# Six attention layers over two batches with state scan and gating

A Trainium2 kernel in raw Bass, and a series of changes to it. Each change is traced through the code, then its result is given.

The kernel builds one list, `SCHED`, and each engine walks it in order, acting on the item kinds it owns. TensorE projects, scores and sums values; ACT takes exponentials and moves projections; DVE normalises and adds residuals; Pool splits keys into bfloat16 parts, masks and takes powers; SP moves operands through DRAM scratch. Three PSUM banks rotate under `bank_full` and `bank_free`, while the score tiles of `step` alternate over two `st_ps` tensors, exponentials over three `probs_e` buffers and masked ones over two `probs_m` buffers. Counting semaphores such as `exp_done`, `values_done`, `masked`, `keys_split`, `chain_s` and `side_s` order the engines. Pool's `own` helper also makes Pool wait for its own previous instruction.

## The inputs

The reference program's inputs, by name, type and shape:

~~~text
x: float32 [2, 256, 128]
ctx_1024: float32 [2, 512, 128]
itok_BxS2_4_31999: int32 [2, 512]
ctxb_2048x64: float32 [2, 512, 64]
mask_BxS2_bf1: bool [2, 512]
L0_xattn_qkv_w: float32 [384, 128]
L0_xattn_qkv_b: float32 [384]
L0_xattn_self_out_w: float32 [128, 128]
L0_xattn_self_out_b: float32 [128]
L0_xattn_q_w: float32 [128, 128]
L0_xattn_q_b: float32 [128]
L0_xattn_kv_w: float32 [256, 128]
L0_xattn_kv_b: float32 [256]
L0_xattn_cross_out_w: float32 [128, 128]
L0_xattn_cross_out_b: float32 [128]
L0_xattn_w12: float32 [1024, 128]
L0_xattn_b12: float32 [1024]
L0_xattn_w3: float32 [128, 512]
L0_xattn_b3: float32 [128]
L0_xattn_ln1_g: float32 [128]
L0_xattn_ln1_b: float32 [128]
L0_xattn_ln2_g: float32 [128]
L0_xattn_ln2_b: float32 [128]
L0_xattn_ln3_g: float32 [128]
L0_xattn_ln3_b: float32 [128]
L1_xattn_A: float32 [64, 64]
L1_xattn_Bmat: float32 [128, 64]
L1_xattn_Cmat: float32 [64, 128]
L1_xattn_W_in: float32 [128, 128]
L1_xattn_b_in: float32 [128]
L1_xattn_W_qkv: float32 [384, 128]
L1_xattn_b_qkv: float32 [384]
L1_xattn_W_o: float32 [128, 128]
L1_xattn_b_o: float32 [128]
L1_xattn_W_prog: float32 [128, 64]
L1_xattn_b_prog: float32 [128]
L1_xattn_g1: float32 [128]
L1_xattn_beta1: float32 [128]
L1_xattn_g2: float32 [128]
L1_xattn_beta2: float32 [128]
L2_xattn_sa_wq: float32 [128, 128]
L2_xattn_sa_bq: float32 [128]
L2_xattn_sa_wk: float32 [128, 128]
L2_xattn_sa_bk: float32 [128]
L2_xattn_sa_wv: float32 [128, 128]
L2_xattn_sa_bv: float32 [128]
L2_xattn_sa_g: float32 [128]
L2_xattn_sa_b: float32 [128]
L2_xattn_ca_wq: float32 [128, 128]
L2_xattn_ca_bq: float32 [128]
L2_xattn_ca_wk: float32 [128, 128]
L2_xattn_ca_bk: float32 [128]
L2_xattn_ca_wv: float32 [128, 128]
L2_xattn_ca_bv: float32 [128]
L2_xattn_ca_g: float32 [128]
L2_xattn_ca_b: float32 [128]
L2_xattn_ffn_w1: float32 [128, 128]
L2_xattn_ffn_b1: float32 [128]
L2_xattn_ffn_w2: float32 [128, 128]
L2_xattn_ffn_b2: float32 [128]
L2_xattn_ffn_g: float32 [128]
L2_xattn_ffn_b: float32 [128]
L3_xattn_Wq: float32 [128, 128]
L3_xattn_Wk: float32 [128, 128]
L3_xattn_Wv: float32 [128, 128]
L3_xattn_Wo: float32 [128, 128]
L3_xattn_g_q: float32 [128]
L3_xattn_g_c: float32 [128]
L3_xattn_g_out: float32 [128]
~~~

## The kernel

This version passes the check below. Parts that the changes do not touch are left out, as marked.

~~~python
from contextlib import ExitStack
import numpy as np
import concourse.bass as bass
from concourse import mybir
ALU = mybir.AluOpType
ACT = mybir.ActivationFunctionType
AX_X = mybir.AxisListType.X
F32 = mybir.dt.float32
BF16 = mybir.dt.bfloat16
U8 = mybir.dt.uint8
B, T, D = 2, 256, 128
S2 = 512
QT = T // 128
S_STATE, P_PROG, F_FF = 64, 64, 512
BIG = 1e30
PARTS = 3
TERMS = 6
Q_TERM = [0, 0, 0, 1, 1, 2]
K_TERM = [0, 1, 2, 0, 1, 0]
HEADS = [16, 16, 8, 16, 16, 16]
KEYS = [T, S2, S2, T, S2, S2]
SA0, CA0, CA1, SA2, CA2, CA3 = range(6)
SCALE = [8 ** -0.5, 8 ** -0.5, 0.25, 1.0 / 16.0, 1.0, 8 ** -0.5]
UNITS = [(layer, b) for layer in range(6) for b in range(B)]
W_COLS = {}
# ... lines 26 to 33 left out
W_TOTAL = _at
W_FIRST = 384
COLS = ["bq0", "bk0", "bq1", "bk1", "bq2", "bk2", "bq3", "bk3", "bq4", "bk4", "g_ln1", "b_ln1", "g_ln2", "b_ln2",
        "g_x1", "b_x1", "g_x2", "b_x2", "b_in", "g_sa", "b_sa", "g_ca", "b_ca", "b_f1", "g_q", "g_c"] + \
       [f"b12_{i}" for i in range(8)]
COL = {n: i for i, n in enumerate(COLS)}
ROWS = ["bv0", "bo0", "bv1", "bo1", "b3", "bv2", "bo2", "bprog", "bv3", "bv4", "bf2"]
ROW = {n: i for i, n in enumerate(ROWS)}
TOKS = ["g_ln1", "b_ln1", "g_ln2", "b_ln2", "g_ln3", "b_ln3", "g_sa", "b_sa", "g_ca", "b_ca", "g_ffn", "b_ffn", "g_out"]
TOK = {n: i for i, n in enumerate(TOKS)}
def bf16_parts(x):
    parts = []
    x = np.float32(x)
    for _ in range(PARTS):
        p = np.float32((np.array(x, np.float32).view(np.uint32) & np.uint32(0xFFFF0000)).view(np.float32))
        if p != 0:
            parts.append(float(p))
        x = np.float32(x - p)
    return parts
SLOPES = (2.0 ** (-8.0 * np.arange(1, 17, dtype=np.float32) / 16)).astype(np.float32)
SLOPE_PARTS = [(h, p) for h in range(16) for p in bf16_parts(SLOPES[h])]
SLOPE_OF = [[n for n, (hh, _) in enumerate(SLOPE_PARTS) if hh == h] for h in range(16)]
GROUPS = [(u, g) for u, (layer, _) in enumerate(UNITS) for g in range(HEADS[layer] // 4)]
GROUP_AT = {ug: gi for gi, ug in enumerate(GROUPS)}
STEPS = [(gi, kt) for gi, (u, _) in enumerate(GROUPS) for kt in range(KEYS[UNITS[u][0]] // 128)]
STEP_AT = {s: n for n, s in enumerate(STEPS)}
LAG = 2
RING = 3
def last_step(u):
    return max(n for n, (gi, _) in enumerate(STEPS) if GROUPS[gi][0] == u) + 1
def tiles(gi):
    n = S2 // KEYS[UNITS[GROUPS[gi][0]][0]]
    return [(qt, j, n) for qt in range(QT) for j in range(0, 4, n)]
def chain(u):
# ... lines 68 to 70 left out
    query = [("qproj", nxt), ("qsplit", nxt), ("qstore", nxt), ("qload", nxt)]
    if layer == SA0:
        return [("attnT", u), ("oproj", u)] + norm("a") + [("nT", u, "a"), ("tok", u, "a")] + query
    if layer == CA0:
# ... lines 75 to 77 left out
    if layer == CA1:
        return [("attnT", u), ("oproj", u)] + norm("a") + [("nT", u, "a"), ("win", u), ("uproj", u)]
    if layer == SA2:
        return [("zstore", u), ("zload", u), ("zadd", u)] + norm("a") + [("nT", u, "a"), ("tok", u, "a")] + query
    if layer == CA2:
# ... lines 83 to 85 left out
def keys_values(u):
    return [("kproj", u), ("ksplit", u), ("kstore", u), ("kload", u), ("vproj", u)]
def context(u):
    return [("cnorm", u), ("cT", u)] + keys_values(u)
def interleave(*lists):
    placed = [((i + 0.5) / len(x), n, i, item) for n, x in enumerate(lists) for i, item in enumerate(x)]
    return [p[3] for p in sorted(placed, key=lambda p: p[:3])]
def schedule():
    out = []
    for u in (0, 1):
        out += [("qproj", u), ("qsplit", u), ("kproj", u), ("ksplit", u), ("qstore", u), ("kstore", u), ("vproj", u), ("qload", u), ("kload", u)]
    waiting = {}
    ends = {u: GROUP_AT[(u, HEADS[UNITS[u][0]] // 4 - 1)] for u in range(len(UNITS))}
    starts = {u: GROUP_AT[(u, 0)] for u in range(len(UNITS))}
    scan_at = starts[2 * SA2]
    extra = {starts[0]: keys_values(2), starts[1]: [("ctxstats",)] + keys_values(3),
             starts[2]: context(4) + [("mod1",), ("mod2",)], starts[3]: context(5),
             starts[4] + 1: keys_values(8), starts[5] + 1: keys_values(9),
             starts[7]: [("maskprep",), ("flag",)], starts[7] + 1: [("kones",)] + context(10), starts[8]: context(11)}
    n_slots = len(GROUPS)
    for slot in range(n_slots + LAG):
        if slot == scan_at:
            rest = [x for gi in range(slot - LAG, slot) for x in steps_of(gi) + [("finish", gi)]]
            out += interleave(rest, waiting.pop(2 * CA1)) + chain(2 * CA1 + 1)
            out += [("scan",)]
            for b in range(B):
                u = 2 * SA2 + b
                out += [("ssm", b), ("xT", b), ("qproj", u), ("qsplit", u), ("kproj", u), ("ksplit", u), ("qstore", u), ("kstore", u),
                        ("vproj", u), ("qload", u), ("kload", u)]
        a = [("scores", slot, i) for i in range(len(tiles(slot)))] if slot < n_slots else []
        m = [("shift", slot - 1)] if 0 < slot <= n_slots and slot != scan_at else []
        gb = slot - LAG
        bs = steps_of(gb) if gb >= 0 and not (scan_at - LAG <= gb < scan_at) else []
        if bs:
            bs = bs + [("finish", gb)]
        if slot == scan_at:
            bs = []
# ... lines 123 to 146 left out
def steps_of(gi):
    n_kt = KEYS[UNITS[GROUPS[gi][0]][0]] // 128
    out = []
    for kt in range(n_kt):
        out.append(("step", STEP_AT[(gi, kt)]))
        if kt:
            out.append(("values", STEP_AT[(gi, kt - 1)]))
    return out + [("values", STEP_AT[(gi, n_kt - 1)])]
SCHED = schedule()
IN_RING = {"scores", "shift", "finish", "attnT", "oproj", "nT", "qproj", "kproj", "vproj", "glu", "ffout", "relu",
           "win", "uproj", "ssm", "xT", "cT", "mod1", "mod2", "flag"}
BANK = {}
_uses = [0] * RING
# ... lines 160 to 165 left out
IN_CHAIN = {"stats", "pow", "norm", "tokd", "qsplit", "zadd", "outmul"}
CHAIN = {}
# ... lines 168 to 173 left out
SIDE = {}
_n = [0] * B
for _i in SCHED:
    if _i[0] == "tok":
        _b = UNITS[_i[1]][1]
        _n[_b] += 1
        SIDE[_i] = _n[_b]
KSPLITS = [i[1] for i in SCHED if i[0] == "ksplit"]
CNORMS = [i[1] for i in SCHED if i[0] == "cnorm"]
NORM_COLS = {(SA0, "a"): ("g_ln1", "b_ln1"), (CA0, "a"): ("g_ln2", "b_ln2"), (CA0, "c"): ("g_x1", "b_x1"),
             (CA1, "a"): ("g_x2", "b_x2"), (SA2, "a"): ("g_sa", "b_sa"), (CA2, "a"): ("g_ca", "b_ca"),
             (CA2, "c"): ("g_q", None)}
NORM_TOKS = {(SA0, "a"): ("g_ln1", "b_ln1"), (CA0, "a"): ("g_ln2", "b_ln2"), (CA0, "b"): ("g_ln3", "b_ln3"),
             (SA2, "a"): ("g_sa", "b_sa"), (CA2, "a"): ("g_ca", "b_ca"), (CA2, "b"): ("g_ffn", "b_ffn")}
RMS = {(CA2, "c"), (CA3, "a")}
FROM_X = {(CA0, "c"), (CA1, "a"), (CA2, "c")}
EPS = {True: 1e-6, False: 1e-5}
def build_program(nc, x_tok, x_t, ctx_tok, ctx_t, probs, mask, w, cols, rows, toks, ident, dist, slopes, tri, qones, out):
    with ExitStack() as stack:
        def sb(name, shape, dt=F32):
            return stack.enter_context(nc.sbuf_tensor(name, shape, dt))
        def sem(name):
            return stack.enter_context(nc.semaphore(name))
# ... lines 197 to 211 left out
        flag_row = sb("flag_row", [1, B])
        flag = sb("flag", [128, B])
        pmean = sb("pmean", [P_PROG, B])
        modrow = sb("modrow", [1, B, 128])
# ... lines 216 to 218 left out
        slope_sb = k_odd[0][:, 8 * S2:8 * S2 + len(SLOPE_PARTS) * 128].rearrange("p (n c) -> p n c", c=128)
        v_self = [sb(f"v_self{b}", [128, 2 * 16 * 16]) for b in range(B)]
        v_even = [sb(f"v_even{b}", [128, 4 * 16 * 16]) for b in range(B)]
        v_odd = [sb(f"v_odd{b}", [128, 4 * 16 * 16]) for b in range(B)]
# ... lines 223 to 230 left out
        X = [sb(f"X{b}", [128, QT, D]) for b in range(B)]
# ... lines 232 to 234 left out
        XT = [sb(f"XT{b}", [128, T]) for b in range(B)]
# ... lines 236 to 254 left out
        cT = sb("cT", [128, S2])
        hT = sb("hT", [128, 4, T])
        mrow = w_sb[0:1, 0:B * S2 // 2].bitcast(BF16).rearrange("p (b t) -> p b t", b=B)
        UT = w_sb[0:S_STATE, 1024:1024 + T * B].rearrange("p (t b) -> p t b", b=B)
        G = w_sb[0:S_STATE, 1536:1536 + T * B].rearrange("p (t b) -> p t b", b=B)
        ring = [stack.enter_context(nc.psum_tensor(f"ring{k}", [128, 512], F32)) for k in range(RING)]
        st_ps = [stack.enter_context(nc.psum_tensor(f"st_ps{i}", [128, 1024], F32)) for i in range(2)]
        o_ps = stack.enter_context(nc.psum_tensor("o_ps", [128, 512], F32))
        scan_ps = st_ps[0][0:S_STATE, 0:512]
        q_dram = [nc.dram_tensor(f"q_scratch{u}", (128, PARTS, T), BF16).ap() for u in range(12)]
        k_dram = [nc.dram_tensor(f"k_scratch{u}", (128, PARTS, KEYS[UNITS[u][0]]), BF16).ap() for u in range(12)]
        z_dram = {u: nc.dram_tensor(f"z_scratch{u}", (16, T, 8), F32).ap() for u in range(12) if UNITS[u][0] in (SA2, CA2)}
        in_first = sem("in_first")
        in_const = sem("in_const")
        in_ctx = sem("in_ctx")
        in_rest = sem("in_rest")
        consts_set = sem("consts_set")
        idb_done = sem("idb_done")
        kones_set = sem("kones_set")
        ones_cleared = sem("ones_cleared")
        bank_full = [sem(f"bank_full{k}") for k in range(RING)]
        bank_free = [sem(f"bank_free{k}") for k in range(RING)]
        chain_s = [sem(f"chain{b}") for b in range(B)]
        side_s = [sem(f"side{b}") for b in range(B)]
        dve_step = sem("dve_step")
        pool_step = sem("pool_step")
        q_stored = [sem(f"q_stored{u}") for u in range(12)]
        q_landed = [sem(f"q_landed{u}") for u in range(12)]
        k_stored = [sem(f"k_stored{u}") for u in range(12)]
        k_landed = [sem(f"k_landed{u}") for u in range(12)]
        z_stored = {u: sem(f"z_stored{u}") for u in z_dram}
        z_landed = {u: sem(f"z_landed{u}") for u in z_dram}
        keys_split = sem("keys_split")
        shift_ready = sem("shift_ready")
        shift_landed = [sem(f"shift_landed{i}") for i in range(4)]
        st_full = sem("st_full")
        exp_done = sem("exp_done")
        masked = sem("masked")
        values_done = sem("values_done")
        o_taken = sem("o_taken")
        gate_done = sem("gate_done")
        cstats_done = sem("cstats_done")
        crs_done = sem("crs_done")
        cn_done = sem("cn_done")
        mask_done = sem("mask_done")
# ... lines 300 to 304 left out
        def W(name, k=128):
            at, n = W_COLS[name]
            return w_sb[0:k, at:at + n]
        def C(name):
            return col_sb[:, COL[name]:COL[name] + 1]
        def v_pack(u):
            layer, b = UNITS[u]
            t = (v_self if layer in (SA0, SA2) else v_even if layer in (CA0, CA2) else v_odd)[b]
            return t[:, :].rearrange("p (t h c) -> p t h c", h=HEADS[layer], c=16 if HEADS[layer] == 16 else 32)
        def base(u):
            return 64 if UNITS[u][0] in (SA0, SA2) else 0
        def k_rows(u, first, end):
            layer, b = UNITS[u]
            return (k_odd if layer in (CA1, CA3) else k_even)[b][base(u) + first:base(u) + end, :]
        def q_rows(u, first, end):
            return q_pack[UNITS[u][1]][base(u) + first:base(u) + end, :]
        def head_dim(u):
            return D // HEADS[UNITS[u][0]]
        def term_rows(u):
            return TERMS * head_dim(u) + (UNITS[u][0] == CA3)
        def claim(e, key):
            k, n = BANK[key]
            if n:
                e.wait_ge(bank_free[k], n)
            return ring[k]
        def filled(e, key):
            k, n = BANK[key]
            e.wait_ge(bank_full[k], n + 1)
            return ring[k]
        def taken(e, key):
            k, n = BANK[key]
            e.wait_ge(bank_free[k], n + 1)
        def full(key):
            return bank_full[BANK[key][0]]
        def free(key):
            return bank_free[BANK[key][0]]
        def chained(e, key):
            e.wait_ge(chain_s[UNITS[key[1]][1]], CHAIN[key])
        def source_ready(e, u):
            layer, b = UNITS[u]
            if layer == SA0:
                e.wait_ge(in_first, 64)
            elif layer == SA2:
                taken(e, ("xT", b))
            else:
                taken(e, ("nT", u - 2, {CA0: "a", CA1: "c", CA2: "a", CA3: "c"}[layer]))
        def query_source(u):
            layer, b = UNITS[u]
            return xT_in[:, b, :] if layer == SA0 else XT[b][:, :]
        def key_source(e, u):
            layer, b = UNITS[u]
            if layer in (SA0, SA2):
                source_ready(e, u)
                return query_source(u)
            if layer in (CA0, CA2):
                e.wait_ge(in_ctx, 16)
                return ctxT_sb[:, b, :]
            taken(e, ("cT", u))
            return cT[:, :]
        block = stack.enter_context(nc.Block())
        @block.sync
        def _(sp):
# ... lines 367 to 382 left out
            for item in SCHED:
                kind = item[0]
                if kind == "qstore":
                    u = item[1]
                    chained(sp, ("qsplit", u))
                    sp.dma_start(q_dram[u], qp[UNITS[u][1]][:, :, :]).then_inc(q_stored[u], 16)
                elif kind == "kstore":
                    u = item[1]
                    n, i = KEYS[UNITS[u][0]], KSPLITS.index(u)
                    sp.wait_ge(keys_split, i + 1)
                    sp.dma_start(k_dram[u], kp[i % 2][:, :, 0:n]).then_inc(k_stored[u], 16)
                elif kind == "qload":
# ... lines 395 to 404 left out
                elif kind == "kload":
# ... lines 406 to 408 left out
                    sp.wait_ge(k_stored[u], 16)
                    if layer in (SA0, CA0, CA1):
                        sp.wait_ge(pool_step, POOL_SETUP)
                    if layer == CA2:
                        sp.wait_ge(st_full, last_step(2 * CA0 + b))
                    if layer == CA3:
                        sp.wait_ge(kones_set, 2)
# ... lines 416 to 443 left out
                elif kind == "outstore":
                    u = item[1]
                    b = UNITS[u][1]
                    chained(sp, ("outmul", u))
                    sp.dma_start(out[b].rearrange("(t p) d -> p t d", p=128), nrm[b][:, :, :]).then_inc(out_landed, 16)
            sp.wait_ge(out_landed, 16 * B)
        @block.tensor
        def _(pe):
            pe.wait_ge(consts_set, 3)
            def bias_row(dst, name, start):
                pe.matmul(dst, ones_row[:, 0:dst.shape[0]], row_sb[:, ROW[name], :], start=start, stop=False)
            def turn(key, src):
                dst = claim(pe, key)
                for qt in range(QT):
                    last = nc.tensor.transpose(dst[:, qt * 128:(qt + 1) * 128], src[:, qt, :], id_sb[:, :])
                last.then_inc(full(key), 1)
            def scores(gi, i):
# ... lines 461 to 464 left out
                if g == 0 and i == 0:
                    pe.wait_ge(q_landed[u], 16 * (TERMS + (layer == CA3)))
                    pe.wait_ge(k_landed[u], 16 * (TERMS + (layer == CA3)))
                    if layer == SA0:
                        pe.wait_ge(in_const, 48)
                dst = claim(pe, ("scores", gi, i))
                for j in range(n):
                    h = 4 * g + j0 + j
                    to = dst[:, j * n_keys:(j + 1) * n_keys]
                    last = nc.tensor.matmul(to, q_rows(u, 0, rows_n)[:, h * T + qt * 128:h * T + (qt + 1) * 128],
                                            k_rows(u, 0, rows_n)[:, h * n_keys:(h + 1) * n_keys], start=True, stop=(layer != SA0))
                    if layer == SA0:
                        for p in SLOPE_OF[h]:
                            last = nc.tensor.matmul(to, slope_sb[:, p, :], dist_sb[:, qt, :], start=False, stop=(p == SLOPE_OF[h][-1]))
                last.then_inc(full(("scores", gi, i)), 1)
            def shift(gi):
                dst = claim(pe, ("shift", gi))
                pe.wait_ge(shift_ready, gi + 1)
                for qt in range(QT):
                    last = nc.tensor.transpose(dst[0:8, qt * 64:(qt + 1) * 64].bitcast(BF16),
                                               shift_p[gi % 2][:, qt, :, :].rearrange("p a h -> p (a h)"), idb_sb[:, :])
                last.then_inc(full(("shift", gi)), 1)
            def step(n):
# ... lines 488 to 496 left out
                for j in range(4):
                    h = 4 * g + j
                    to = dst[:, j * T:(j + 1) * T]
                    last = nc.tensor.matmul(to, k_rows(u, 0, rows_n)[:, h * n_keys + kt * 128:h * n_keys + (kt + 1) * 128],
                                            q_rows(u, 0, rows_n)[:, h * T:(h + 1) * T], start=True, stop=(layer != SA0))
                    if layer == SA0:
                        for p in SLOPE_OF[h]:
                            last = nc.tensor.matmul(to, slope_sb[:, p, :], dist_sb[:, kt, :], start=False, stop=(p == SLOPE_OF[h][-1]))
                last.then_inc(st_full, 1)
            def values(n):
                gi, kt = STEPS[n]
                u, g = GROUPS[gi]
                layer, b = UNITS[u]
                v = v_pack(u)
                wide = v.shape[3]
                last_kt = KEYS[layer] // 128 - 1
                pe.wait_ge(exp_done, n + 1)
                if kt == 0:
                    if g == 0:
                        taken(pe, ("vproj", u))
                        if layer == SA2:
                            pe.wait_ge(ones_cleared, b + 1)
                    if gi:
                        pe.wait_ge(o_taken, gi)
                e = probs_e[n % 3]
                if layer == SA2:
                    for j in range(4):
                        to = o_ps[32 * j:32 * j + wide, 0:T]
                        nc.tensor.matmul(to, den_sb[:, :], e[:, j * T:(j + 1) * T], start=(kt == 0), stop=False, skip_group_check=True)
                    if kt == 1:
                        for j in range(4):
                            nc.tensor.matmul(o_ps[32 * j:32 * j + wide, 0:128], v[:, kt, 4 * g + j, :], e[:, j * T:j * T + 128],
                                             start=False, stop=False, skip_group_check=True)
                    pe.wait_ge(masked, MASKED_AT[n] + 1)
                    for j in range(4):
                        last = nc.tensor.matmul(o_ps[32 * j:32 * j + wide, kt * 128:(kt + 1) * 128], v[:, kt, 4 * g + j, :],
                                                probs_m[n % 2][:, j, :], start=False, stop=(kt == last_kt), skip_group_check=True)
                else:
                    for j in range(4):
                        last = nc.tensor.matmul(o_ps[32 * j:32 * j + wide, 0:T], v[:, kt, 4 * g + j, :], e[:, j * T:(j + 1) * T],
                                                start=(kt == 0), stop=(kt == last_kt), skip_group_check=True)
                last.then_inc(values_done, 1)
            def scan():
                for b in range(B):
                    taken(pe, ("uproj", 2 * CA1 + b))
                pe.wait_ge(exp_done, last_step(2 * CA1 + 1))
                nc.tensor.matmul(scan_ps, W("at", S_STATE), UT[:, :, :].rearrange("p t b -> p (t b)"),
                                 start=True, stop=False, skip_group_check=True).then_inc(scan_pre, 1)
                for t in range(2, T):
                    pe.wait_ge(scan_g, t - 1)
                    nc.tensor.matmul(scan_ps[:, (t - 1) * B:t * B], W("at", S_STATE), G[:, t - 1, :], start=False,
                                     stop=(t == T - 1), skip_group_check=True).then_inc(scan_h, 1)
            for item in SCHED:
# ... lines 550 to 581 left out
                elif kind == "nT":
                    chained(pe, ("norm", item[1], item[2]))
                    turn(item, nrm[UNITS[item[1]][1]])
                elif kind == "xT":
# ... lines 586 to 593 left out
                elif kind in ("qproj", "kproj"):
# ... lines 595 to 599 left out
                    else:
                        src = key_source(pe, u)
                    if layer != SA0:
                        pe.wait_ge(in_rest, 128)
                    dst = claim(pe, item)
# ... lines 605 to 655 left out
                elif kind == "ssm":
# ... lines 657 to 663 left out
                    last.then_inc(full(item), 1)
                elif kind == "mod1":
                    pe.wait_ge(in_rest, 128)
                    dst = claim(pe, item)
# ... lines 668 to 671 left out
                elif kind == "mod2":
                    taken(pe, ("mod1",))
                    dst = claim(pe, item)
                    for b in range(B):
# ... lines 676 to 678 left out
                    last.then_inc(full(item), 1)
                elif kind == "flag":
                    pe.wait_ge(mask_done, 2)
                    dst = claim(pe, item)
                    nc.tensor.matmul(dst[:, 0:B], ones_row[:, :], flag_row[:, :], start=True, stop=True).then_inc(full(item), 1)
        @block.scalar
        def _(act):
            act.wait_ge(in_first, 64)
            for item in SCHED:
                kind = item[0]
                if kind == "step":
                    n = item[1]
                    act.wait_ge(st_full, n + 1)
                    if n >= 3:
                        act.wait_ge(values_done, n - 2)
                    nc.scalar.activation(probs_e[n % 3][:, :], st_ps[n % 2][:, :], ACT.Exp).then_inc(exp_done, 1)
                elif kind == "finish":
                    gi = item[1]
                    act.wait_ge(values_done, STEP_AT[(gi, KEYS[UNITS[GROUPS[gi][0]][0]] // 128 - 1)] + 1)
                    if gi >= 2:
                        filled(act, ("finish", gi - 2))
# ... lines 700 to 724 left out
                elif kind == "kproj":
# ... lines 726 to 729 left out
                    if i >= 1:
                        act.wait_ge(keys_split, i)
                    nc.scalar.activation(kf[:, 0:n], src[:, 0:n], ACT.Identity, bias=C(f"bk{layer}") if layer != CA3 else 0.0)\
                        .then_inc(free(item), 1)
                elif kind == "vproj":
# ... lines 735 to 740 left out
                    if layer >= SA2:
                        act.wait_ge(values_done, last_step({SA2: 2 * SA0, CA2: 2 * CA0, CA3: 2 * CA1}[layer] + b))
                    if layer == CA3:
                        act.wait_ge(kones_set, 2)
                        taken(act, ("flag",))
                    nc.scalar.activation(v_pack(u)[:, :, :, 0:hd], src[:, 0:nkt * 128].rearrange("p (t h d) -> p t h d", t=nkt, d=hd),
                                         ACT.Copy, scale=flag[:, b:b + 1] if layer == CA3 else 1.0).then_inc(free(item), 1)
                elif kind == "glu":
                    u, f = item[1], item[2]
# ... lines 750 to 763 left out
                elif kind == "scan":
                    act.wait_ge(scan_pre, 1)
                    for t in range(1, T):
                        if t >= 2:
                            act.wait_ge(scan_h, t - 1)
                        nc.scalar.activation(G[:, t, :], scan_ps[:, (t - 1) * B:t * B], ACT.Silu).then_inc(scan_g, 1)
                elif kind == "mod1":
                    src = filled(act, item)
                    nc.scalar.activation(pmean[:, :], src[0:P_PROG, 0:B], ACT.Copy).then_inc(free(item), 1)
                elif kind == "mod2":
                    src = filled(act, item)
                    nc.scalar.activation(modrow[:, :, :], src[0:1, 0:B * 128].rearrange("p (b d) -> p b d", b=B), ACT.Copy).then_inc(free(item), 1)
                elif kind == "flag":
                    src = filled(act, item)
                    nc.scalar.activation(flag[:, :], src[:, 0:B], ACT.Copy).then_inc(free(item), 1)
        @block.vector
        def _(dve):
            steps = [0]
            def own(ins):
                steps[0] += 1
                ins.then_inc(dve_step, 1)
            def after_own():
                dve.wait_ge(dve_step, steps[0])
# ... lines 787 to 796 left out
            def residual(u):
                b = UNITS[u][1]
                done = [SIDE[i] for i in SCHED[:SCHED.index(("oproj", u) if ("oproj", u) in BANK else ("zadd", u))] if i[0] == "tok" and UNITS[i[1]][1] == b]
                if done:
                    dve.wait_ge(side_s[b], max(done))
                else:
                    dve.wait_ge(in_rest, 128)
            for item in SCHED:
# ... lines 805 to 833 left out
                elif kind in ("oproj", "ffout"):
# ... lines 835 to 837 left out
                    if kind == "ffout":
                        dve.wait_ge(side_s[b], SIDE[("tok", u, "a")])
                    else:
                        residual(u)
# ... lines 842 to 853 left out
                elif kind == "stats":
# ... lines 855 to 857 left out
                    if tag == "c":
                        chained(dve, ("tokd", u, "b"))
                    elif tag == "b":
                        taken(dve, ("ffout", u))
                    elif layer in (SA2, CA2):
                        chained(dve, ("zadd", u))
                    else:
                        taken(dve, ("oproj", u))
# ... lines 866 to 877 left out
                elif kind == "norm":
                    u, tag = item[1], item[2]
                    layer, b = UNITS[u]
                    rms, src = (layer, tag) in RMS, X[b] if (layer, tag) in FROM_X else r[b]
                    chained(dve, ("pow", u, tag))
                    for qt in range(QT):
                        if rms:
# ... lines 885 to 888 left out
                elif kind == "tokd":
                    u, tag = item[1], item[2]
                    layer, b = UNITS[u]
                    g, bias = NORM_TOKS[(layer, tag)]
                    chained(dve, ("norm", u, tag))
                    own(nc.vector.tensor_tensor(r[b][:, :, :], nrm[b][:, :, :], tok_sb[:, TOK[g]:TOK[g] + 1, :].broadcast_to([128, QT, D]), ALU.mult))
                    after_own()
                    nc.vector.tensor_tensor(X[b][:, :, :], r[b][:, :, :], tok_sb[:, TOK[bias]:TOK[bias] + 1, :].broadcast_to([128, QT, D]), ALU.add)\
                        .then_inc(chain_s[b], 1)
                elif kind == "outmul":
                    u = item[1]
                    b = UNITS[u][1]
                    chained(dve, ("norm", u, "a"))
                    nc.vector.tensor_tensor(nrm[b][:, :, :], nrm[b][:, :, :], tok_sb[:, TOK["g_out"]:TOK["g_out"] + 1, :].broadcast_to([128, QT, D]), ALU.mult)\
                        .then_inc(chain_s[b], 1)
# ... lines 904 to 932 left out
                elif kind == "ctxstats":
# ... lines 934 to 944 left out
                    nc.vector.tensor_scalar(cve[:, 0, :], cmv[:, :, 1], EPS[False], None, ALU.add).then_inc(cstats_done, 1)
                elif kind == "maskprep":
                    own(nc.vector.tensor_scalar(mrow, mask_sb[:, :, :], -1.0, BIG, ALU.add, ALU.mult))
                    after_own()
                    nc.vector.tensor_reduce(flag_row[:, :], mask_sb[:, :, :], AX_X, ALU.max).then_inc(mask_done, 2)
                elif kind == "scan":
# ... lines 951 to 955 left out
                    nc.vector.tensor_tensor(G[:, :, :], G[:, :, :], UT[:, :, :], ALU.add).then_inc(states_done, 1)
        @block.gpsimd
        def _(pool):
            steps = [0]
            def own(ins):
                steps[0] += 1
                ins.then_inc(pool_step, 1)
                pool.wait_ge(pool_step, steps[0])
            for b in range(B):
                own(nc.gpsimd.memset(k_even[b][96:128, 0:16 * T], 1.0))
            own(nc.gpsimd.memset(half[:, :], -0.5))
            for tensors, heads, wide, at in ((v_self, 16, 16, 8), (v_even, 16, 16, 8), (v_odd, 8, 32, 16)):
                for b in range(B):
                    own(nc.gpsimd.memset(tensors[b][:, :], 0.0))
                    own(nc.gpsimd.memset(tensors[b][:, :].rearrange("p (t h c) -> p t h c", h=heads, c=wide)[:, :, :, at:at + 1], 1.0))
            for b in range(B):
                own(nc.gpsimd.memset(k_even[b][32:64, :], 1.0))
                own(nc.gpsimd.memset(k_odd[b][96:128, 0:8 * S2], 1.0))
            assert steps[0] == POOL_SETUP
            for item in SCHED:
                kind = item[0]
                if kind == "pow":
                    u, tag = item[1], item[2]
                    b = UNITS[u][1]
                    chained(pool, ("stats", u, tag))
                    nc.gpsimd.tensor_tensor(rs[b][:, :], ve[b][:, :], half[:, 0:QT], ALU.pow).then_inc(chain_s[b], 1)
                    chained(pool, item)
                elif kind == "tok":
                    u, tag = item[1], item[2]
                    layer, b = UNITS[u]
                    g, bias = NORM_TOKS[(layer, tag)]
                    chained(pool, ("norm", u, tag))
                    own(nc.gpsimd.tensor_tensor(X[b][:, :, :], nrm[b][:, :, :], tok_sb[:, TOK[g]:TOK[g] + 1, :].broadcast_to([128, QT, D]), ALU.mult))
                    nc.gpsimd.tensor_tensor(X[b][:, :, :], X[b][:, :, :], tok_sb[:, TOK[bias]:TOK[bias] + 1, :].broadcast_to([128, QT, D]), ALU.add)\
                        .then_inc(side_s[b], 1)
                    pool.wait_ge(side_s[b], SIDE[item])
                elif kind == "ksplit":
                    u = item[1]
                    n, i = KEYS[UNITS[u][0]], KSPLITS.index(u)
                    f, p = kf, kp[i % 2]
                    taken(pool, ("kproj", u))
                    if i >= 2:
                        pool.wait_ge(k_stored[KSPLITS[i - 2]], 16)
                    own(nc.gpsimd.tensor_copy(p[:, 0, 0:n], f[:, 0:n]))
                    own(nc.gpsimd.tensor_tensor(f[:, 0:n], f[:, 0:n], p[:, 0, 0:n], ALU.subtract))
                    own(nc.gpsimd.tensor_copy(p[:, 1, 0:n], f[:, 0:n]))
                    nc.gpsimd.tensor_tensor(p[:, 2, 0:n], f[:, 0:n], p[:, 1, 0:n], ALU.subtract).then_inc(keys_split, 1)
                    pool.wait_ge(keys_split, i + 1)
                elif kind == "values":
                    n = item[1]
                    gi, kt = STEPS[n]
                    if UNITS[GROUPS[gi][0]][0] == SA2:
                        pool.wait_ge(exp_done, n + 1)
                        pool.wait_ge(values_done, n - 1)
                        src = probs_e[n % 3][:, :].rearrange("p (j t) -> p j t", j=4)[:, :, kt * 128:(kt + 1) * 128]
                        nc.gpsimd.tensor_tensor(probs_m[n % 2][:, :, :], src, tri_sb[:, :].unsqueeze(1).broadcast_to([128, 4, 128]), ALU.mult).then_inc(masked, 1)
                        pool.wait_ge(masked, MASKED_AT[n] + 1)
                elif kind == "ctxstats":
                    pool.wait_ge(cstats_done, 1)
                    for i in range(2):
                        nc.gpsimd.tensor_tensor(crs[:, i, :], cve[:, i, :], half[:, :], ALU.pow).then_inc(crs_done, 1)
                        pool.wait_ge(crs_done, i + 1)
                elif kind == "cnorm":
                    u = item[1]
                    layer, b = UNITS[u]
                    i = CNORMS.index(u)
                    pool.wait_ge(crs_done, 2)
                    if i:
                        k, n = BANK[("cT", CNORMS[i - 1])]
                        pool.wait_ge(bank_full[k], n + 1)
                    for kt in range(4):
                        t = 4 * b + kt
                        if layer == CA1:
                            last = nc.gpsimd.tensor_scalar(cn[:, kt, :], ctx_sb[:, b, kt, :], cmv[:, t, 0:1], crs[:, 0, t:t + 1], ALU.subtract, ALU.mult)
                        else:
                            last = nc.gpsimd.tensor_scalar(cn[:, kt, :], ctx_sb[:, b, kt, :], crs[:, 1, t:t + 1], None, ALU.mult)
                        if kt < 3:
                            own(last)
                    last.then_inc(cn_done, 1)
                    pool.wait_ge(cn_done, i + 1)
                elif kind == "mod1":
                    for b in range(B):
                        pool.wait_ge(values_done, last_step(2 * SA0 + b))
                        nc.gpsimd.memset(v_self[b][:, :].rearrange("p (t h c) -> p t h c", h=16, c=16)[:, :, :, 8:9], 0.0).then_inc(ones_cleared, 1)
                        pool.wait_ge(ones_cleared, b + 1)
                elif kind == "kones":
                    for b in range(B):
                        pool.wait_ge(st_full, last_step(2 * CA1 + b))
                        pool.wait_ge(values_done, last_step(2 * CA1 + b))
                        own(nc.gpsimd.memset(v_odd[b][:, :], 0.0))
                        own(nc.gpsimd.memset(v_odd[b][:, :].rearrange("p (t h c) -> p t h c", h=16, c=16)[:, :, :, 8:9], 1.0))
                        nc.gpsimd.memset(k_odd[b][32:64, :], 1.0).then_inc(kones_set, 1)
                        pool.wait_ge(kones_set, b + 1)
POOL_SETUP = 19
GLUS = [i for i in SCHED if i[0] == "glu"]
MASKED_AT = {n: i for i, n in enumerate(it[1] for it in SCHED if it[0] == "values" and UNITS[GROUPS[STEPS[it[1]][0]][0]][0] == SA2)}
def kernel(**inputs):
    import ml_dtypes
    import concourse.bacc as bacc
    from concourse.bass_utils import run_bass_kernel_spmd
    a = {k: np.asarray(v) for k, v in inputs.items()}
    L0, L1, L2, L3 = (lambda n, i=i: a[f"L{i}_xattn_{n}"] for i in range(4))
    f32 = np.float32
    def pad(m):
        return np.concatenate([m, np.zeros((128 - m.shape[0], m.shape[1]), m.dtype)], 0) if m.shape[0] < 128 else m
# ... lines 1061 to 1105 left out
    args = [nc.dram_tensor(k, v.shape, mybir.dt.from_np(v.dtype), kind="ExternalInput").ap() for k, v in arrays.items()]
    out = nc.dram_tensor("out_dram", (B, T, D), F32, kind="ExternalOutput").ap()
# ... lines 1108 to 1111 left out
~~~

## The check

Each version is built for the chip and then run in the instruction-level simulator with its race detector on. The run must end, and the outputs must be finite and agree with the reference within bounds. A version can fail by a data race (a PSUM bank conflict among them), a semaphore race, a deadlock, NaN or inf, wrong values, a read of memory that it has not written, or a refusal by the build. The simulator fills memory that was never written with NaN and refuses most reads of bytes that still belong to an earlier tile.

## Change 1, to the kernel above

~~~diff
--- before.py
+++ after.py
@@ -514,8 +514,6 @@
                 if kt == 0:
                     if g == 0:
                         taken(pe, ("vproj", u))
-                        if layer == SA2:
-                            pe.wait_ge(ones_cleared, b + 1)
                     if gi:
                         pe.wait_ge(o_taken, gi)
                 e = probs_e[n % 3]
~~~

The change removes the TensorE wait on `ones_cleared` before the first `values` matmuls of an `SA2` unit. Two things are to be checked: whether some other chain of waits orders the `mod1` memset of `v_self[b]` before those matmuls read it, and whether that memset is still ordered after the last `SA0` read of `v_self[b]`.

`mod1` is entered at `starts[2]`, slot 8, and the `SA2` groups are 20 to 27, so Pool meets `mod1` before any `SA2` multiply. Inside it Pool holds itself with `pool.wait_ge(ones_cleared, b + 1)` for both b, so each later multiply into `probs_m` is issued after both memsets have completed. In `values`, a step with `kt == 0` first runs the `den_sb` matmuls, which read no `v`. Its first read of `v` stands behind `pe.wait_ge(masked, MASKED_AT[n] + 1)`. The `if kt == 1:` block reads `v` before its own `masked` wait, but after the one of `kt` 0 in TensorE's queue. Memset, multiply, `masked`, matmul is a complete chain.

The memset follows `pool.wait_ge(values_done, last_step(2 * SA0 + b))`. An `SA0` unit has 4 groups of 2 key tiles, so the thresholds are 8 and 16. Each `values` step increments on its last matmul, and the Trainium skill (TensorE: Matmul & The Clock Gate) states that matmuls complete in program order. All `SA0` reads have therefore ended, and this line is untouched.

Verdict: it passes the check.

Result: the version passed the check.

## Change 2, to the kernel above

~~~diff
--- before.py
+++ after.py
@@ -979,7 +979,6 @@
                     b = UNITS[u][1]
                     chained(pool, ("stats", u, tag))
                     nc.gpsimd.tensor_tensor(rs[b][:, :], ve[b][:, :], half[:, 0:QT], ALU.pow).then_inc(chain_s[b], 1)
-                    chained(pool, item)
                 elif kind == "tok":
                     u, tag = item[1], item[2]
                     layer, b = UNITS[u]
@@ -988,7 +987,6 @@
                     own(nc.gpsimd.tensor_tensor(X[b][:, :, :], nrm[b][:, :, :], tok_sb[:, TOK[g]:TOK[g] + 1, :].broadcast_to([128, QT, D]), ALU.mult))
                     nc.gpsimd.tensor_tensor(X[b][:, :, :], X[b][:, :, :], tok_sb[:, TOK[bias]:TOK[bias] + 1, :].broadcast_to([128, QT, D]), ALU.add)\
                         .then_inc(side_s[b], 1)
-                    pool.wait_ge(side_s[b], SIDE[item])
                 elif kind == "ksplit":
                     u = item[1]
                     n, i = KEYS[UNITS[u][0]], KSPLITS.index(u)
~~~

The change removes the waits with which Pool, after the `pow` instruction and after the final add of `tok`, waits for that instruction's own increment of `chain_s[b]` or `side_s[b]`. Two things are to be checked: whether every later access to `rs[b]` and `ve[b]` is ordered after the `pow`, and whether every later access to `X[b]`, the next `tok` included, is ordered after the add.

`pow` reads `ve[b]`, writes `rs[b]` and adds one to `chain_s[b]`. DVE's `norm` begins with `chained(dve, ("pow", u, tag))`, and a later `stats` for that b stands behind this wait in DVE's queue. Pool's next `pow` begins with `chained(pool, ("stats", u, tag))`, a later count of the same semaphore. Both buffers are reused only after the `pow` has completed.

The add of `tok` raises `side_s[b]`. DVE waits on that semaphore itself: `ffout` on `SIDE[("tok", u, "a")]`, and `residual(u)` on `max(done)`, every earlier `tok` of that b before the unit's `oproj`, or its `zadd` where it has no `oproj`.

The next `tok` waits for `chained(pool, ("norm", u, tag))`. That `norm` is on DVE's queue behind the unit's residual step: `stats` waits for `("oproj", u)` or `("zadd", u)`. So DVE has already seen the previous add's increment, and Pool inherits it before the multiply rewrites `X[b]`. The multiply keeps its `own` wait before the add, so each `tok` is ordered inside as well.

Verdict: it passes the check.

Result: the version passed the check.

## Change 3, to the kernel above

~~~diff
--- before.py
+++ after.py
@@ -1009,12 +1009,10 @@
                         pool.wait_ge(values_done, n - 1)
                         src = probs_e[n % 3][:, :].rearrange("p (j t) -> p j t", j=4)[:, :, kt * 128:(kt + 1) * 128]
                         nc.gpsimd.tensor_tensor(probs_m[n % 2][:, :, :], src, tri_sb[:, :].unsqueeze(1).broadcast_to([128, 4, 128]), ALU.mult).then_inc(masked, 1)
-                        pool.wait_ge(masked, MASKED_AT[n] + 1)
                 elif kind == "ctxstats":
                     pool.wait_ge(cstats_done, 1)
                     for i in range(2):
                         nc.gpsimd.tensor_tensor(crs[:, i, :], cve[:, i, :], half[:, :], ALU.pow).then_inc(crs_done, 1)
-                        pool.wait_ge(crs_done, i + 1)
                 elif kind == "cnorm":
                     u = item[1]
                     layer, b = UNITS[u]
~~~

The change removes Pool's waits on its own increments of `masked`, after the multiply into `probs_m`, and of `crs_done`, after each power in `ctxstats`. Two things are to be checked: whether each rewrite of `probs_m[n % 2]` is ordered after the multiply two steps earlier, and whether both halves of `crs` are complete before `cnorm` reads them.

`probs_m` has two buffers, and the `SA2` steps are 64 to 79. Before the multiply of step n Pool runs `pool.wait_ge(values_done, n - 1)`, so `values` steps up to n - 2 have finished. For n = 66 that includes step 64, whose matmuls read `probs_m[0]` after waiting for `masked` to count multiply 64. Write, read and rewrite of each buffer are therefore ordered. The source is safe too: ACT refills `probs_e[n % 3]` at step n + 3 once `values_done` is n + 1. Two adjacent multiplies may overlap, but the Trainium skill (GPSIMD Engine Reference) has every core take instructions in turn and completion join all eight, so `masked` rises in order.

The two powers of `ctxstats` write `crs[:, 0, :]` and `crs[:, 1, :]` and read `cve[:, 0, :]` and `cve[:, 1, :]`, so neither needs the other. Each adds one to `crs_done`. `cnorm` opens with `pool.wait_ge(crs_done, 2)`, a count that only both completions together reach. Both halves are written before the first `tensor_scalar` into `cn` reads a column of `crs`.

Verdict: it passes the check.

Result: the version passed the check.
